# A change to a kernel

A Trainium2 kernel in raw Bass. Each change is traced through the code before it is run; then its result is given, and at the end why.

## The inputs

From the reference program:

~~~python
kernel_name = 'mk_early_fusion_d1_tok_img768_r4_7822e2'
~~~

The reference program's inputs, by name, type and shape:

~~~text
x: float32 [32, 3, 224, 224]
txt: float32 [32, 128, 192]
L0_tok_W_lin: float32 [192, 768]
L0_tok_b_lin: float32 [192]
L0_tok_cls_token: float32 [1, 192]
L0_attn_qkv_w: float32 [3, 192, 192]
L0_attn_c_proj_w: float32 [192, 192]
L0_ffn_shared_gate: float32 [192, 384]
L0_ffn_shared_up: float32 [192, 384]
L0_ffn_shared_down: float32 [384, 192]
L0_ffn_routed_gate: float32 [3, 192, 384]
L0_ffn_routed_up: float32 [3, 192, 384]
L0_ffn_routed_down: float32 [3, 384, 192]
L0_ffn_router_w: float32 [192, 3]
L0_ffn_routing_bias: float32 [3]
~~~

## The kernel

This version passes the check below. Parts that the changes do not touch are left out, as marked.

~~~python
from contextlib import ExitStack
import concourse.bass as bass
from concourse import mybir
F32 = mybir.dt.float32
F32R = mybir.dt.float32r
I32 = mybir.dt.int32
ALU = mybir.AluOpType
ACT = mybir.ActivationFunctionType
AX_X = mybir.AxisListType.X
BATCH, CHANNELS, IMAGE = 32, 3, 224
GRID = 14
PATCH = IMAGE // GRID
PATCH_DIM = CHANNELS * PATCH * PATCH
PATCHES = GRID * GRID
TXT, DIM = 128, 192
HEADS, HEAD_DIM = 12, 16
EXPERTS, INNER = 3, 384
FFNS = EXPERTS + 1
TOKENS = 1 + PATCHES + TXT
LN_EPS, RMS_EPS, ATTN_SCALE = 1e-5, 1.1920928955078125e-07, 0.12
RSQRT_MAGIC = 0x5F3759DF
RSQRT_STEPS = 11
P = 128
H = 64
KT = PATCH_DIM // P
TILES = 3
SEEN = 1 + PATCHES
SEEN1 = SEEN - P
TXT1 = P - SEEN1
REAL2 = TXT - TXT1
COLS2 = REAL2 + 1
COLS = 2 * P + COLS2
COLS1 = COLS - P
TILE_AT = [0, P, 2 * P]
TILE_COLS = [P, P, COLS2]
QK = 2 * DIM
REST = DIM - P
WIDE = DIM + REST
BLOCKS = DIM // H
PAIRS = HEADS // 2
GROUP = 4
GROUPS = HEADS // GROUP
SLOT = 32
HALF_V = DIM // 2
QV = DIM + HALF_V
P_LAST = COLS
P_MID = COLS + COLS2
P_COLS = P_MID + COLS1
W_QKV, W_PROJ = 0, 3 * DIM
W_ROWS = 4 * DIM
R_COLS = EXPERTS + EXPERTS % 2
CHUNKS = INNER // P
UNITS = FFNS * CHUNKS
SUMS = 2 * FFNS
SPLIT_AT = [0, 4, 8, 10, 11, 12]
QKV_BANK = [6, 0, 2]
N2_BANK = [3, 0, 1]
VALUE_BANK = [2, 3, 0]
KEEP_BANK = [6, 7, 2, 3, 6, 7]
XT_BANK, YT_BANK, EMBED_BANK, ROUTER_BANK, ROUTE_BANK, PROJ_BANK = 6, 4, 2, 0, 7, 0
SPLIT_PARTS = len(SPLIT_AT) - 1
START_EMBED_BANK, START_XT_BANK = [EMBED_BANK, 4], [XT_BANK, 4]
START_QKV_BANK = [QKV_BANK, [0, 4, 2]]
START_SCORE_BANK = [0, 4]
START_KEEP_BANK = [KEEP_BANK, [6, 7, 3, 6, 7, 3]]
class Signal:
    def __init__(self, sem, per_batch):
        self.sem, self.per_batch = sem, per_batch
    def at(self, batch, count):
        return self.per_batch * batch + count
def later(batch):
    return not (isinstance(batch, int) and batch == 0)
def build(nc, xp, txt, w_tok, bias, w_a, w_b, w_ffn, w_route, w_down, b_router, rot_cos, rot_sin,
          mask, identity, out):
    with ExitStack() as ctx:
        def sb(name, shape, dt=F32):
            return ctx.enter_context(nc.sbuf_tensor(name, shape, dt))
        def signal(name, per_batch):
            return Signal(ctx.enter_context(nc.semaphore(name)), per_batch)
        def f32(view):
            return view.bitcast(F32)
        ident = sb("ident", [P, P])
        ident_r = sb("ident_r", [P, P], F32R)
        bias_rows = sb("bias_rows", [P, 2, DIM])
        router_bias = sb("router_bias", [R_COLS, 1])
        cos_t = sb("cos_t", [P, TILES, 2 * HEAD_DIM])
        sin_t = sb("sin_t", [P, TILES, HEAD_DIM])
        causal = sb("causal", [P, P])
        power = sb("power", [P, 3, TILES])
        w_tok_s = sb("w_tok_s", [P, KT, DIM])
        wa_hi = sb("wa_hi", [P, W_ROWS], F32R)
        wa_lo = sb("wa_lo", [P, W_ROWS], F32R)
        wb = sb("wb", [P, W_ROWS], F32R)
        wf = sb("wf", [P, UNITS, BLOCKS, 2, P], F32R)
        wr = sb("wr", [P, BLOCKS, R_COLS], F32R)
        w_down_s = sb("w_down_s", [P, UNITS, DIM])
        x_s = sb("x_s", [P, KT, SEEN])
        h0 = sb("h0", [P, TILES, DIM])
        stats = sb("stats", [P, TILES, 6])
        mean_var = sb("mean_var", [P, TILES, 2])
        rstd = sb("rstd", [P, 4, TILES])
        rows = sb("rows", [P, TILES, BLOCKS, 2, H])
        xt = sb("xt", [P, 4, COLS], F32R)
# ... lines 104 to 112 left out
        probs = sb("probs", [P, HEADS, P_COLS])
        y_cols = sb("y_cols", [P, GROUPS, COLS])
        y_wide = sb("y_wide", [P, TILES, WIDE])
        row_sum = sb("row_sum", [P, TILES, HEADS])
# ... lines 117 to 122 left out
        route = sb("route", [P, 8, TILES, EXPERTS])
        tanh_g = sb("tanh_g", [P, 2, COLS])
        gated = sb("gated", [P, 2, COLS])
        ht = sb("ht", [P, UNITS, COLS])
        o = sb("o", [P, TILES, DIM])
        squares = sb("squares", [P, TILES * QK])
        warm = sb("warm", [P, TILES])
        wide = rows[:].rearrange("p t b a d -> p t (b a d)")[:, :, 0:WIDE]
        ps = ctx.enter_context(nc.psum_tensor("ps", [P, 8, 512], F32))
        GATE, UP = (2, 4, 6), (3, 5, 7)
        s_const = ctx.enter_context(nc.semaphore("constants_loaded"))
        s_bias = ctx.enter_context(nc.semaphore("bias_rows_loaded"))
        s_txt0 = ctx.enter_context(nc.semaphore("first_text_loaded"))
        s_x1 = ctx.enter_context(nc.semaphore("second_image_loaded"))
        s_rows_high = ctx.enter_context(nc.semaphore("rows_high"))
        s_main = ctx.enter_context(nc.semaphore("n1_main_applied"))
        s_ffn_high = ctx.enter_context(nc.semaphore("ffn_high"))
        s_v1 = ctx.enter_context(nc.semaphore("second_v_evicted"))
        s_tok = ctx.enter_context(nc.semaphore("embed_weights_loaded"))
        s_rows = ctx.enter_context(nc.semaphore("raw_rows_loaded"))
        s_ffn = [ctx.enter_context(nc.semaphore(f"raw_ffn_{j}_loaded")) for j in range(SPLIT_PARTS)]
        s_down = ctx.enter_context(nc.semaphore("raw_down_loaded"))
        s_rows_split = ctx.enter_context(nc.semaphore("rows_split"))
        s_ffn_split = ctx.enter_context(nc.semaphore("ffn_split"))
        s_clear = ctx.enter_context(nc.semaphore("buffers_cleared"))
        s_power = ctx.enter_context(nc.semaphore("power_kept"))
        s_halve = ctx.enter_context(nc.semaphore("down_halved"))
# ... lines 150 to 156 left out
        qkv_done = signal("qkv_done", TILES)
        qk_turned = signal("qk_turned", 2 * GROUPS)
        score_done = signal("score_done", 2 * PAIRS)
        value_done = signal("value_done", GROUPS)
        y_turned = signal("y_turned", 1)
        yt_turned = signal("yt_turned", 2)
        proj_done = signal("proj_done", 2)
        n2_turned = signal("n2_turned", BLOCKS)
        unit_done = signal("unit_done", UNITS)
        down_done = signal("down_done", SUMS)
        router_done = signal("router_done", 1)
# ... lines 168 to 173 left out
        qk_hi = signal("qk_hi", 2)
        qt_kept = signal("qt_kept", GROUPS)
        exp_done = signal("exp_done", 2 * PAIRS)
        y_kept = signal("y_kept", GROUPS)
        yt_hi = signal("yt_hi", 2)
        n2_applied = signal("n2_applied", 1)
        xt2_hi = signal("xt2_hi", BLOCKS)
        route_exp = signal("route_exp", 1)
        tanh_done = signal("tanh_done", UNITS)
        h0_ready = signal("h0_ready", 2)
        n1_moments = signal("n1_moments", 1)
# ... lines 185 to 191 left out
        qk_lo = signal("qk_lo", 2)
        kt_kept = signal("kt_kept", GROUPS)
        masked = signal("masked", 2 * PAIRS)
        y_ready = signal("y_ready", 1)
# ... lines 196 to 200 left out
        xt2_lo = signal("xt2_lo", BLOCKS)
        route_seen = signal("route_seen", 1)
        gate_used = signal("gate_used", UNITS)
        h_ready = signal("h_ready", UNITS)
        summed = signal("summed", SUMS)
        stats_chain = signal("stats_chain", 1)
        rms_chain = signal("rms_chain", 2 + RSQRT_STEPS)
        row_chain = signal("row_chain", 2)
        stats2_chain = signal("stats2_chain", 1)
        pick_chain = signal("pick_chain", 7)
        def shaped(view, dims, offset=0):
            return bass.AP(view.tensor, view.offset + offset, [list(view.ap[0]), *dims])
        def accumulator(e, t):
            return ps[0:TILE_COLS[t], (6 if e == 1 else 4) + t // 2, (t % 2) * DIM:(t % 2 + 1) * DIM]
        def split_part(split, high):
            s = 0 if high == (split is q_split) else 1
            return shaped(split[:], [[4 * HEAD_DIM, TILES * PAIRS], [4, HEAD_DIM], [1, 2]], 2 * s)
        def rotated_part(a):
            return shaped(rotated[:], [[2 * HEAD_DIM, TILES * PAIRS], [2, HEAD_DIM], [1, 2]],
                          a * TILES * DIM)
        def qkv_part(t, at, width, bank=QKV_BANK):
            return ps[:, bank[t]:bank[t] + 2, at:at + width]
# ... lines 223 to 232 left out
        def turns(engine, turn, last=BATCH - 2):
            with engine.Fori(2, last) as i:
                turn(i, True, True, True, True)
            for i in range(last, BATCH + 1):
                turn(i, i + 2 < BATCH, i + 1 < BATCH, i < BATCH, True)
        @block.sync
        def _(sp):
# ... lines 240 to 259 left out
            def double_rows(m, kept):
                done = qk_doubled[m].sem
                sp.dma_start(f32(qt[1 - kept:P:2, m, :]), f32(qt[kept:P:2, m, :])).then_inc(done, 16)
                sp.dma_start(f32(kt[1 - kept:P:4, m, :]), f32(kt[kept + 2:P:4, m, :])).then_inc(done, 16)
                sp.dma_start(f32(kt[3 - kept:P:4, m, :]), f32(kt[kept:P:4, m, :])).then_inc(done, 16)
            def turn(i, E, L, A, F):
                b0, b1, b2, b3 = i + 2, i + 1, i, i - 1
                if L:
                    if A:
                        sp.wait_ge(h1_ready.sem, h1_ready.at(b2, 1))
                    sp.wait_ge(h0_ready.sem, h0_ready.at(b1, 2))
                    sp.wait_ge(txt_loaded.sem, txt_loaded.at(b1 - 1, 32))
                    sp.dma_start(residual[:], h0[:]).then_inc(res_copied.sem, 16)
                if E:
# ... lines 274 to 276 left out
                    sp.dma_start(h0[0:REAL2, 2, :], txt[b0, TXT1:TXT, :]).then_inc(txt_loaded.sem, 16)
                if E and not (isinstance(i, int) and b0 + 1 >= BATCH):
                    sp.wait_ge(embedded.sem, embedded.at(b0, 1))
                    sp.dma_start(x_s[:], xp[b0 + 1]).then_inc(x_loaded.sem, 16)
                if L:
                    for g in range(GROUPS):
                        sp.wait_ge(qt_kept.sem, qt_kept.at(b1, g + 1))
                        sp.wait_ge(kt_kept.sem, kt_kept.at(b1, g + 1))
                        double_rows(2 * g, 0)
                        double_rows(2 * g + 1, 1)
# ... lines 287 to 290 left out
            def double_all(b):
                for g in range(GROUPS):
                    sp.wait_ge(qt_kept.sem, qt_kept.at(b, g + 1))
                    sp.wait_ge(kt_kept.sem, kt_kept.at(b, g + 1))
                    double_rows(2 * g, 0)
                    double_rows(2 * g + 1, 1)
# ... lines 297 to 314 left out
        def _(pe):
            def mm(dst, lhs, rhs, first, last):
                return nc.tensor.matmul(dst, lhs, rhs, start=first, stop=last)
            def turned(dst, src, n):
                return nc.tensor.transpose(dst, src, ident[0:n, 0:n])
            def tile_cols(t):
                return slice(TILE_AT[t], TILE_AT[t] + TILE_COLS[t])
            def split_by_rows(dst, act_t, cols, w0, w1):
                w = slice(w0, w1)
                dst = dst[0:cols.stop - cols.start]
                mm(dst, act_t[:, 0, cols], wa_hi[:, w], True, False)
                mm(dst, act_t[:, 0, cols], wa_lo[:, w], False, False)
                mm(dst, act_t[:, 1, cols], wa_hi[:, w], False, False)
                mm(dst, act_t[:, 2, cols], wb[:, w], False, False)
                return mm(dst, act_t[:, 3, cols], wb[:, w], False, True)
            def turn_wide(half, wide, bank, done):
                for t in range(TILES):
                    n = TILE_COLS[t]
                    last = turned(ps[:, bank + half, tile_cols(t)], wide[0:n, t, half * P:half * P + P], n)
                last.then_inc(done.sem, 1)
            def embed_from(x, bank):
                for t, n in enumerate((P, SEEN1)):
                    for j in range(KT):
                        last = mm(ps[0:n, bank, t * DIM:(t + 1) * DIM], x[:, j, t * P:t * P + n],
                                  w_tok_s[:, j, :], j == 0, j == KT - 1)
                last.then_inc(embedded.sem, 1)
            def embed(b):
                pe.wait_ge(x_loaded.sem, x_loaded.at(b - 1, 16))
                embed_from(x_s, EMBED_BANK)
            def unit(k, b, L, A):
                if k == 0:
                    pe.wait_ge(xt2_hi.sem, xt2_hi.at(b, BLOCKS))
                    pe.wait_ge(xt2_lo.sem, xt2_lo.at(b, BLOCKS))
                    if L:
                        pe.wait_ge(h0_ready.sem, h0_ready.at(b + 2, 2))
                    if A:
                        pe.wait_ge(qt_kept.sem, qt_kept.at(b + 1, 2))
                        pe.wait_ge(kt_kept.sem, kt_kept.at(b + 1, 2))
                elif k == 1:
                    if later(b):
                        pe.wait_ge(summed.sem, summed.at(b - 1, SUMS))
                elif k == 2:
                    if A:
                        pe.wait_ge(qt_kept.sem, qt_kept.at(b + 1, GROUPS))
                        pe.wait_ge(kt_kept.sem, kt_kept.at(b + 1, GROUPS))
                    pe.wait_ge(route_seen.sem, route_seen.at(b, 1))
                else:
                    pe.wait_ge(h_ready.sem, h_ready.at(b, k - 2))
                for j in range(BLOCKS):
                    for w, x in ((0, 0), (0, 1), (1, 0)):
                        first, last = j + w + x == 0, j == BLOCKS - 1 and w == 1
                        mm(ps[:, GATE[k % 3], 0:COLS], wf[0:H, k, j, w, :], xt2[0:H, j, x, :], first, last)
                        done = mm(ps[:, UP[k % 3], 0:COLS], wf[H:P, k, j, w, :], xt2[H:P, j, x, :], first, last)
                done.then_inc(unit_done.sem, 1)
            def score(n, b, F):
                p = n // 2
                if n:
                    pe.wait_ge(exp_done.sem, exp_done.at(b, n))
                elif F:
                    pe.wait_ge(route_exp.sem, route_exp.at(b - 1, 1))
                if n % 2 == 0:
                    pe.wait_ge(qk_doubled[p].sem, qk_doubled[p].at(b, 48))
                score_products(n, 0)
            def score_products(n, bank):
                p = n // 2
                for j in range(2):
                    r = slice(H * j, H * j + H)
                    if n % 2 == 0:
                        mm(ps[:, bank + j, 0:COLS], kt[r, p, 0:P], qt[r, p, :], True, True)
                    else:
                        last = mm(ps[:, bank + j, 0:COLS1], kt[r, p, P:2 * P], qt[r, p, P:COLS], True, True)
                if n % 2 == 0:
                    for j in range(2):
                        r = slice(H * j, H * j + H)
                        last = mm(ps[0:COLS2, bank + j, P_LAST:P_MID], kt[r, p, tile_cols(2)], qt[r, p, tile_cols(2)], True, True)
                last.then_inc(score_done.sem, 1)
            def start_score(n):
                if n < 2:
                    pe.wait_ge(squared.sem, squared.at(1, n + 1))
                else:
                    pe.wait_ge(exp_done.sem, exp_done.at(0, n - 1))
                if n % 2 == 0:
                    pe.wait_ge(qk_doubled[n // 2].sem, qk_doubled[n // 2].at(0, 48))
                score_products(n, START_SCORE_BANK[n % 2])
            def value(g, b, F):
                if g == 0:
                    pe.wait_ge(v_kept.sem, v_kept.at(b, TILES))
                    if F:
                        pe.wait_ge(h_ready.sem, h_ready.at(b - 1, UNITS - 2))
                elif g == 2:
                    pe.wait_ge(exp_done.sem, exp_done.at(b, 2 * PAIRS))
                pe.wait_ge(masked.sem, masked.at(b, 4 * g + 4))
                for t in range(TILES):
                    k = REAL2 if t == 2 else P
                    at = [0, P_MID, P_LAST][t]
                    for j in range(GROUP):
                        head, at_head = GROUP * g + j, GROUP * g + 2 * (j % 2) + j // 2
                        last = mm(ps[SLOT * j:SLOT * j + SLOT, VALUE_BANK[g], TILE_AT[t]:COLS], v_ones[0:k, head // 6, t, head % 6, :],
                                  probs[0:k, at_head, at:at + COLS - TILE_AT[t]], t == 0, t == TILES - 1)
                last.then_inc(value_done.sem, 1)
            def norm1_turn(b, F, bank=XT_BANK):
                pe.wait_ge(n1_applied.sem, n1_applied.at(b, 1))
                if F:
                    pe.wait_ge(h_ready.sem, h_ready.at(b - 2, UNITS))
                for half in range(2):
                    turn_wide(half, wide, bank, n1_turned)
            def y_to_rows(b):
                pe.wait_ge(y_kept.sem, y_kept.at(b, GROUPS))
                for t in range(TILES):
                    n = TILE_COLS[t]
                    for g in range(GROUPS):
                        last = turned(ps[0:n, t, g * P:(g + 1) * P], y_cols[:, g, tile_cols(t)], P)
                last.then_inc(y_turned.sem, 1)
            def project_qkv(t, b, A, bank=QKV_BANK):
                if t == 0:
                    pe.wait_ge(xt_hi.sem, xt_hi.at(b, 2))
                    pe.wait_ge(xt_lo.sem, xt_lo.at(b, 2))
                    if A:
                        pe.wait_ge(y_ready.sem, y_ready.at(b - 1, 1))
                split_by_rows(ps[:, bank[t], 0:QV], xt, tile_cols(t), W_QKV, W_QKV + QV)
                split_by_rows(ps[:, bank[t] + 1, 0:QV], xt, tile_cols(t), W_QKV + QV,
                              W_QKV + 2 * QV).then_inc(qkv_done.sem, 1)
            def y_to_cols(b, F):
                pe.wait_ge(y_ready.sem, y_ready.at(b, 1))
                if F:
                    pe.wait_ge(summed.sem, summed.at(b - 1, 2))
                for half in range(2):
                    turn_wide(half, y_wide, YT_BANK, yt_turned)
            def project_y(b):
                pe.wait_ge(yt_hi.sem, yt_hi.at(b, 2))
                pe.wait_ge(yt_lo.sem, yt_lo.at(b, 2))
                for t in range(TILES):
                    last = split_by_rows(ps[:, PROJ_BANK + t // 2, (t % 2) * DIM:(t % 2 + 1) * DIM], xt, tile_cols(t),
                                         W_PROJ, W_PROJ + DIM)
                    if t:
                        last.then_inc(proj_done.sem, 1)
            def norm2_turn(b):
                pe.wait_ge(n2_applied.sem, n2_applied.at(b, 1))
                for j in range(BLOCKS):
                    for t in range(TILES):
                        n = TILE_COLS[t]
                        x = rows[0:n, t, j].rearrange("p a d -> p (a d)")
                        last = turned(ps[:, N2_BANK[j], tile_cols(t)], x, n)
                    last.then_inc(n2_turned.sem, 1)
            def qk_turn(n, b, E, A):
                bank = KEEP_BANK[n]
                if n < 2:
                    pe.wait_ge(qk_lo.sem, qk_lo.at(b, n + 1))
                elif n == 2:
                    if E:
                        pe.wait_ge(h0_ready.sem, h0_ready.at(b + 1, 2))
                elif n == 3:
                    if A:
                        pe.wait_ge(xt2_lo.sem, xt2_lo.at(b - 1, 1))
                elif n == 4:
                    pe.wait_ge(qt_kept.sem, qt_kept.at(b, 1))
                elif n == 5:
                    pe.wait_ge(kt_kept.sem, kt_kept.at(b, 1))
                qk_group(n, bank)
            def qk_group(n, bank):
                g = n // 2
                for t in range(TILES):
                    c, at = TILE_COLS[t], t * PAIRS + 2 * g
                    x = (q_split, k_split)[n % 2][0:c, at:at + 2].rearrange("p h d s b -> p (h d s b)")
                    last = nc.tensor.transpose(ps[:, bank, tile_cols(t)].bitcast(F32R), x, ident_r[0:c, 0:c])
                last.then_inc(qk_turned.sem, 1)
            def router(b):
                pe.wait_ge(xt2_hi.sem, xt2_hi.at(b, BLOCKS))
                pe.wait_ge(xt2_lo.sem, xt2_lo.at(b, BLOCKS))
                for j in range(BLOCKS):
                    for x in range(2):
                        last = mm(ps[0:R_COLS, ROUTER_BANK, 0:COLS], wr[:, j, :], xt2[:, j, x, :],
                                  j + x == 0, j + x == BLOCKS)
                last.then_inc(router_done.sem, 1)
            def route_turn(b):
                pe.wait_ge(route_exp.sem, route_exp.at(b, 1))
                for t in range(TILES):
                    last = turned(ps[:, ROUTE_BANK, t * P:(t + 1) * P], route_e[:, t * P:(t + 1) * P], P)
                last.then_inc(route_turned.sem, 1)
            def down(e, t, b):
                if t == 0 and e == 0:
                    pe.wait_ge(h_ready.sem, h_ready.at(b, UNITS))
                for c in range(CHUNKS):
                    last = mm(accumulator(e, t), ht[:, CHUNKS * e + c, tile_cols(t)], w_down_s[:, CHUNKS * e + c, :],
                              c == 0, c == CHUNKS - 1)
                if t:
                    last.then_inc(down_done.sem, 1)
            def turn(i, E, L, A, F):
                b0, b1, b2, b3 = i + 2, i + 1, i, i - 1
                for k in range(UNITS):
                    if F:
                        unit(k, b3, L, A)
                    if F and k == 0:
                        if A:
                            pe.wait_ge(kt_kept.sem, kt_kept.at(b2, GROUPS))
                        route_turn(b3)
                    if A:
                        score(k, b2, F)
                if A:
                    for g in range(GROUPS):
                        value(g, b2, F)
                if F:
                    down(0, 0, b3)
                if A:
                    y_to_rows(b2)
                if L:
                    norm1_turn(b1, F)
                if F:
                    down(0, 1, b3)
                    down(0, 2, b3)
                if L:
                    for t in range(TILES):
                        project_qkv(t, b1, A)
                if A:
                    y_to_cols(b2, F)
                if F and L:
                    pe.wait_ge(squared.sem, squared.at(b1, 1))
                if F:
                    for t in range(TILES):
                        down(1, t, b3)
                if A and L:
                    pe.wait_ge(squared.sem, squared.at(b1, 2))
                if A:
                    project_y(b2)
                if F:
                    pe.wait_ge(summed.sem, summed.at(b3, 2))
                    for t in range(TILES):
                        down(2, t, b3)
                if L:
                    pe.wait_ge(squared.sem, squared.at(b1, 3))
                if E:
                    embed(b0)
                if A:
                    norm2_turn(b2)
                if F:
                    pe.wait_ge(summed.sem, summed.at(b3, 6))
                    down(3, 0, b3)
                    down(3, 1, b3)
                if L:
                    if F:
                        pe.wait_ge(summed.sem, summed.at(b3, 4))
                    for n in range(2 * GROUPS):
                        qk_turn(n, b1, E, A)
                if F:
                    down(3, 2, b3)
                if A:
                    router(b2)
            def start_qk_turn(n, b):
                bank = START_KEEP_BANK[b][n]
                if n < 2:
                    pe.wait_ge(qk_lo.sem, qk_lo.at(b, n + 1))
                elif b and n == 3:
                    pe.wait_ge(qt_kept.sem, qt_kept.at(1, 1))
                elif n == 4:
                    pe.wait_ge((kt_kept if b else qt_kept).sem, qt_kept.at(b, 1))
                elif n == 5:
                    pe.wait_ge((qt_kept if b else kt_kept).sem, qt_kept.at(b, 2 if b else 1))
                qk_group(n, bank)
            pe.wait_ge(s_clear, 2)
# ... lines 574 to 586 left out
            norm1_turn(1, False, START_XT_BANK[1])
            for n in range(2 * GROUPS):
                start_qk_turn(n, 0)
            for t in range(TILES):
                if t == 2:
                    pe.wait_ge(qt_kept.sem, qt_kept.at(0, 2))
                    pe.wait_ge(kt_kept.sem, kt_kept.at(0, 2))
                project_qkv(t, 1, False, START_QKV_BANK[1])
            for n in range(2 * PAIRS):
                start_score(n)
            pe.wait_ge(squared.sem, squared.at(1, TILES))
            for g in range(GROUPS):
                value(g, 0, False)
            y_to_rows(0)
            for n in range(3):
                start_qk_turn(n, 1)
            y_to_cols(0, False)
            for n in range(3, 2 * GROUPS):
                start_qk_turn(n, 1)
            project_y(0)
            embed(2)
            pe.wait_ge(qt_kept.sem, qt_kept.at(1, GROUPS))
            pe.wait_ge(kt_kept.sem, kt_kept.at(1, GROUPS))
            norm2_turn(0)
            router(0)
# ... lines 612 to 617 left out
        def _(act):
            def copy(dst, src):
                return nc.scalar.activation(dst, src, ACT.Copy)
            def scaled(dst, src, coef, t):
                return nc.scalar.activation(dst, src, ACT.Identity, bias=coef[:, 3, t:t + 1], scale=coef[:, 0, t:t + 1])
            def tanh(k, b):
                act.wait_ge(unit_done.sem, unit_done.at(b, k + 1))
                if k >= 2:
                    act.wait_ge(gate_used.sem, gate_used.at(b, k - 1))
                nc.scalar.activation(tanh_g[:, k % 2, :], ps[:, GATE[k % 3], 0:COLS], ACT.Tanh,
                                     scale=0.5).then_inc(tanh_done.sem, 1)
            def exp(n, b, bank=0):
                p = 2 * (n // 2)
                act.wait_ge(score_done.sem, score_done.at(b, n + 1))
                if n % 2 == 0:
                    dst, src = probs[:, p:p + 2, 0:P_MID], ps[:, bank:bank + 2, 0:P_MID]
                else:
                    dst, src = probs[:, p:p + 2, P_MID:P_COLS], ps[:, bank:bank + 2, 0:COLS1]
                nc.scalar.activation(dst, src, ACT.Exp, scale=ATTN_SCALE).then_inc(exp_done.sem, 1)
            def keep_high(h, dst, bank, turned, b, done):
                act.wait_ge(turned.sem, turned.at(b, h + 1))
                copy(dst, ps[:, bank, 0:COLS]).then_inc(done.sem, 1)
            def turn(i, E, L, A, F):
                b0, b1, b2, b3 = i + 2, i + 1, i, i - 1
                for k in range(UNITS):
                    if F:
                        tanh(k, b3)
                    if A:
                        exp(k, b2)
                    if L and k >= 6:
                        t = (k - 6) // 2
                        if k == 6:
# ... lines 650 to 652 left out
                        else:
                            last = scaled(wide[:, t, DIM:WIDE], h0[:, t, P:DIM], rstd, t)
                        if k == UNITS - 1:
                            last.then_inc(n1_applied.sem, 1)
                if A:
                    for g in range(GROUPS):
                        act.wait_ge(value_done.sem, value_done.at(b2, g + 1))
                        copy(y_cols[:, g, :], ps[:, VALUE_BANK[g], 0:COLS]).then_inc(y_kept.sem, 1)
                if L:
                    for h in range(2):
                        keep_high(h, xt[:, 2 * h, :], XT_BANK + h, n1_turned, b1, xt_hi)
                    for t in range(TILES):
                        act.wait_ge(qkv_done.sem, qkv_done.at(b1, t + 1))
# ... lines 666 to 672 left out
                if A:
                    for h in range(2):
                        keep_high(h, xt[:, 2 * h, :], YT_BANK + h, yt_turned, b2, yt_hi)
                    act.wait_ge(n2_ready.sem, n2_ready.at(b2, 1))
                    for t in range(TILES):
                        twice = shaped(h1[:], [[H, BLOCKS], [0, 2], [1, H]], t * DIM)
# ... lines 679 to 684 left out
                if A:
                    for j in range(BLOCKS):
                        keep_high(j, xt2[:, j, 0, :], N2_BANK[j], n2_turned, b2, xt2_hi)
                if L:
                    for g in range(GROUPS):
                        act.wait_ge(qk_turned.sem, qk_turned.at(b1, 2 * g + 1))
                        twice = shaped(ps[:], [[0, 2], [1, COLS]], KEEP_BANK[2 * g] * 512)
                        copy(qt[:, 2 * g:2 * g + 2, :], twice).then_inc(qt_kept.sem, 1)
                if A:
                    act.wait_ge(router_done.sem, router_done.at(b2, 1))
                    nc.scalar.activation(route_e[0:R_COLS, 0:COLS], ps[0:R_COLS, ROUTER_BANK, 0:COLS], ACT.Exp, scale=-1.0,
                                         bias=router_bias[:, 0:1]).then_inc(route_exp.sem, 1)
            def start_norm1(b):
                act.wait_ge(n1_ready.sem, n1_ready.at(b, 1))
                if b:
                    act.wait_ge(n1_turned.sem, n1_turned.at(0, 2))
                for t in range(TILES):
                    scaled(wide[:, t, 0:DIM], start_h[b][:, t, :], rstd, t).then_inc(s_main, 1)
                act.wait_ge(s_main, TILES * (b + 1))
                copy(wide[:, :, DIM:WIDE], wide[:, :, P:DIM]).then_inc(n1_applied.sem, 1)
# ... lines 705 to 717 left out
            def start_qk_high(b):
                for a, split in enumerate((q_split, k_split)):
                    act.wait_ge(rot_ready.sem, rot_ready.at(b, a + 1))
                    copy(split_part(split, True), rotated_part(a)).then_inc(qk_hi.sem, 1)
            def start_keep_q(g, b):
                act.wait_ge(qk_turned.sem, qk_turned.at(b, 2 * g + 1))
                twice = shaped(ps[:], [[0, 2], [1, COLS]], START_KEEP_BANK[b][2 * g] * 512)
                copy(qt[:, 2 * g:2 * g + 2, :], twice).then_inc(qt_kept.sem, 1)
# ... lines 726 to 742 left out
            start_qk_high(0)
            for g in range(GROUPS):
                start_keep_q(g, 0)
            act.wait_ge(qk_lo.sem, qk_lo.at(0, 2))
# ... lines 747 to 750 left out
            start_qk_high(1)
            for g in range(GROUPS):
                act.wait_ge(value_done.sem, value_done.at(0, g + 1))
                copy(y_cols[:, g, :], ps[:, VALUE_BANK[g], 0:COLS]).then_inc(y_kept.sem, 1)
# ... lines 755 to 760 left out
            for h in range(2):
                keep_high(h, xt[:, 2 * h, :], YT_BANK + h, yt_turned, 0, yt_hi)
            start_keep_q(2, 1)
            act.wait_ge(n2_ready.sem, n2_ready.at(0, 1))
# ... lines 765 to 771 left out
            act.wait_ge(s_halve, 1)
            nc.scalar.activation(route_e[0:R_COLS, 0:COLS], ps[0:R_COLS, ROUTER_BANK, 0:COLS], ACT.Exp, scale=-1.0,
                                 bias=router_bias[:, 0:1]).then_inc(route_exp.sem, 1)
            turn(1, True, True, True, True)
            turns(act, turn)
        @block.gpsimd
        def _(pool):
            def mask_last(p, b):
                pool.wait_ge(exp_done.sem, exp_done.at(b, 2 * p + 1))
                d = probs[0:REAL2, 2 * p:2 * p + 2, P_LAST:P_MID]
                nc.gpsimd.tensor_tensor(d, d, shaped(causal[0:REAL2], [[0, 2], [1, COLS2]]), ALU.mult).then_inc(masked.sem, 1)
            def mask_full(p, b):
                pool.wait_ge(exp_done.sem, exp_done.at(b, 2 * p + 2))
                d = shaped(probs[:], [[P_COLS, 2], [P_MID, 2], [1, P]], 2 * p * P_COLS)
                nc.gpsimd.tensor_tensor(d, d, shaped(causal[:], [[0, 2], [0, 2], [1, P]]), ALU.mult).then_inc(masked.sem, 1)
            def inverse_root(b, moments, mv, coef, root, ready):
                pool.wait_ge(moments.sem, moments.at(b, 1))
                nc.gpsimd.tensor_tensor(coef[:, 1, :], mv[:, :, 1], power[:, 0, :], ALU.add).then_inc(root.sem, 1)
                pool.wait_ge(root.sem, root.at(b, 1))
                nc.gpsimd.tensor_tensor(coef[:, 0, :], coef[:, 1, :], power[:, 1, :], ALU.pow).then_inc(root.sem, 1)
                pool.wait_ge(root.sem, root.at(b, 2))
                nc.gpsimd.tensor_tensor(coef[:, 2, :], mv[:, :, 0], coef[:, 0, :], ALU.mult).then_inc(root.sem, 1)
                pool.wait_ge(root.sem, root.at(b, 3))
                nc.gpsimd.tensor_tensor(coef[:, 3, :], coef[:, 2, :], power[:, 2, :], ALU.mult).then_inc(ready.sem, 1)
            def turn(i, E, L, A, F):
                for p in range(PAIRS):
                    if A:
                        mask_last(p, i)
                        mask_full(p, i)
                    if L and p == 1:
                        inverse_root(i + 1, n1_moments, mean_var, rstd, n1_root, n1_ready)
                if A:
                    inverse_root(i, n2_moments, mean_var2, rstd2, n2_root, n2_ready)
            for n, value in enumerate((LN_EPS, -0.5, -1.0)):
                nc.gpsimd.memset(power[:, n, :], value).then_inc(s_power, 1)
            pool.wait_ge(s_power, 3)
            for b in range(2):
                inverse_root(b, n1_moments, mean_var, rstd, n1_root, n1_ready)
            for p in range(PAIRS):
                mask_last(p, 0)
                mask_full(p, 0)
            inverse_root(0, n2_moments, mean_var2, rstd2, n2_root, n2_ready)
            turn(1, True, True, True, True)
            turns(pool, turn)
        @block.vector
        def _(dve):
            v = nc.vector
            def gate(k, b):
                dve.wait_ge(tanh_done.sem, tanh_done.at(b, k + 1))
                v.scalar_tensor_tensor(out=gated[:, k % 2, :], in0=tanh_g[:, k % 2, :], scalar=1.0,
                                       in1=ps[:, GATE[k % 3], 0:COLS], op0=ALU.add, op1=ALU.mult).then_inc(gate_used.sem, 1)
            def up(k, b):
                dve.wait_ge(gate_used.sem, gate_used.at(b, k + 1))
                v.tensor_tensor(ht[:, k, :], gated[:, k % 2, :], ps[:, UP[k % 3], 0:COLS], ALU.mult).then_inc(h_ready.sem, 1)
            def sum_up(n, b):
                e = n // 2
                dve.wait_ge(down_done.sem, down_done.at(b, n + 1))
                if n == 0 and later(b):
                    dve.wait_ge(stored.sem, stored.at(b - 1, 32))
                if e:
                    dve.wait_ge(summed.sem, summed.at(b, n - 1))
                for t in ((0, 1), (2,))[n % 2]:
                    c, d = TILE_COLS[t], accumulator(e, t)
                    if e == 0:
                        last = v.tensor_tensor(o[0:c, t, :], d, h1[0:c, t, :], ALU.add)
                    else:
                        last = v.scalar_tensor_tensor(out=o[0:c, t, :], in0=d, scalar=route[0:c, 6, t, e - 1:e],
                                                      in1=o[0:c, t, :], op0=ALU.mult, op1=ALU.add)
                last.then_inc(summed.sem, 1)
            def embed_sum(b):
                dve.wait_ge(res_copied.sem, res_copied.at(b - 2, 16))
                dve.wait_ge(n1_applied.sem, n1_applied.at(b - 1, 1))
                bias_sum(b, h0, EMBED_BANK)
            def bias_sum(b, h, bank):
                dve.wait_ge(embedded.sem, embedded.at(b, 1))
                for t, n in enumerate((P, SEEN1)):
                    v.tensor_tensor(h[0:n, t, :], ps[0:n, bank, t * DIM:(t + 1) * DIM],
                                    bias_rows[0:n, t, :], ALU.add).then_inc(h0_ready.sem, 1)
            def moments(x, st, chain, b, coef, mv, done):
                for t in range(TILES):
                    last = v.bn_stats(st[:, t, :], x[:, t, :])
                last.then_inc(chain.sem, 1)
                dve.wait_ge(chain.sem, chain.at(b, 1))
                v.tensor_copy(coef[:, 2, 0:1], st[:, 0, 0:1])
                for t in range(TILES):
                    last = v.bn_aggr(mv[:, t, :], st[:, t, :])
                last.then_inc(done.sem, 1)
            def keep_low(h, dst, hi, bank, high, b, low):
                dve.wait_ge(high.sem, high.at(b, h + 1))
                v.tensor_tensor(dst, ps[:, bank, 0:COLS], f32(hi), ALU.subtract).then_inc(low.sem, 1)
            half = HEAD_DIM // 2
            def norm2_low(j, b):
                keep_low(j, xt2[:, j, 1, :], xt2[:, j, 0, :], N2_BANK[j], xt2_hi, b, xt2_lo)
            def rotate(t, b):
                rot = shaped(rotated[:], [[TILES * DIM, 2], [2 * HEAD_DIM, PAIRS], [1, 2 * HEAD_DIM]], t * DIM)
                dve.wait_ge(qk_kept.sem, qk_kept.at(b, t + 1))
                for a in range(2):
                    s = shaped(sin_t[:], [[0, 2], [0, PAIRS], [1, half]], t * HEAD_DIM + a * half)
                    cross = shaped(crossed[:], [[TILES * DIM // 2, 2], [HEAD_DIM, PAIRS], [1, half]],
                                   t * DIM // 2 + a * half)
                    v.tensor_tensor(cross, rot[:, :, :, HEAD_DIM * (1 - a):HEAD_DIM * (1 - a) + half], s,
                                    ALU.mult).then_inc(rot_crossed.sem, 1)
                c = shaped(cos_t[:], [[0, 2], [0, PAIRS], [1, 2 * HEAD_DIM]], t * 2 * HEAD_DIM)
                dve.wait_ge(rot_crossed.sem, rot_crossed.at(b, 2 * t + 2))
                v.tensor_tensor(rot, rot, c, ALU.mult).then_inc(rot_scaled.sem, 1)
            def rms_sum(b):
                dve.wait_ge(squared.sem, squared.at(b, TILES))
                src = shaped(squares[:], [[2 * HEAD_DIM, TILES * HEADS], [1, 2], [2, HEAD_DIM]])
                dst = shaped(rms[:, 1, :], [[2, TILES * HEADS], [1, 2]])
                v.tensor_reduce(dst, src, AX_X, ALU.add).then_inc(rms_chain.sem, 1)
            def rotate_add(b):
                r = shaped(rotated[:], [[2 * HEAD_DIM, TILES * HEADS], [HEAD_DIM, 2], [1, half]])
                cr = shaped(crossed[:], [[HEAD_DIM, TILES * HEADS], [half, 2], [1, half]])
                dve.wait_ge(rot_scaled.sem, rot_scaled.at(b, TILES))
                v.tensor_tensor(r, r, cr, ALU.add).then_inc(rot_added.sem, 1)
# ... lines 887 to 902 left out
            def rms_scale(a, b):
                if a == 0:
                    dve.wait_ge(rot_added.sem, rot_added.at(b, 1))
                    dve.wait_ge(rms_chain.sem, rms_chain.at(b, 2 + RSQRT_STEPS))
                scale = shaped(rms[:, 0, :], [[2, TILES * PAIRS], [0, HEAD_DIM], [1, 2]], a * TILES * HEADS)
                v.tensor_tensor(rotated_part(a), rotated_part(a), scale, ALU.mult).then_inc(rot_ready.sem, 1)
            def low_part(a, b):
                dve.wait_ge(qk_hi.sem, qk_hi.at(b, a + 1))
                split = (q_split, k_split)[a]
                v.tensor_tensor(split_part(split, False), rotated_part(a), f32(split_part(split, True)),
                                ALU.subtract).then_inc(qk_lo.sem, 1)
            def keep_k(g, b, bank=KEEP_BANK):
                dve.wait_ge(qk_turned.sem, qk_turned.at(b, 2 * g + 2))
                twice = shaped(ps[:], [[0, 2], [1, COLS]], bank[2 * g + 1] * 512)
                v.tensor_copy(kt[:, 2 * g:2 * g + 2, :], twice).then_inc(kt_kept.sem, 1)
            def divide_rows(b):
                dve.wait_ge(y_turned.sem, y_turned.at(b, 1))
                yr = ps[:, 0:TILES, 0:QK].rearrange("p t (h s) -> p t h s", h=HEADS)
                v.reciprocal(row_sum[:, 0:2, :], yr[:, 0:2, :, HEAD_DIM]).then_inc(row_chain.sem, 1)
                v.reciprocal(row_sum[0:COLS2, 2, :], yr[0:COLS2, 2, :, HEAD_DIM]).then_inc(row_chain.sem, 1)
                dve.wait_ge(row_chain.sem, row_chain.at(b, 2))
                for at, first in ((0, 0), (DIM, P // HEAD_DIM)):
                    n = HEADS - first
                    last = v.tensor_tensor(y_wide[:, :, at:at + n * HEAD_DIM].rearrange("p t (h d) -> p t h d", h=n),
                                           yr[:, :, first:HEADS, 0:HEAD_DIM],
                                           shaped(row_sum[:], [[HEADS, TILES], [1, n], [0, HEAD_DIM]], first), ALU.mult)
                last.then_inc(y_ready.sem, 1)
            def add_residual(b):
                if later(b):
                    dve.wait_ge(res_copied.sem, res_copied.at(b - 1, 16))
                dve.wait_ge(proj_done.sem, proj_done.at(b, 1))
                v.tensor_tensor(h1[:, 0:2].rearrange("p t d -> p (t d)"), ps[:, PROJ_BANK, 0:QK],
                                residual[:, 0:2].rearrange("p t d -> p (t d)"), ALU.add)
                dve.wait_ge(proj_done.sem, proj_done.at(b, 2))
                v.tensor_tensor(h1[:, 2], ps[:, PROJ_BANK + 1, 0:DIM], residual[:, 2], ALU.add).then_inc(h1_ready.sem, 1)
            def route_sum(b):
                dve.wait_ge(route_turned.sem, route_turned.at(b, 1))
                e = shaped(ps[:], [[P, TILES], [1, EXPERTS]], ROUTE_BANK * 512)
                v.tensor_scalar(route[:, 1], e, 1.0, None, ALU.add).then_inc(route_seen.sem, 1)
            def route_pick(n, b):
                s = [route[:, 2, :, e] for e in range(EXPERTS)]
                keep = [route[:, 3, :, e] for e in range(EXPERTS)]
                m = [route[:, 4, :, e] for e in range(EXPERTS)]
                if n == 0:
                    dve.wait_ge(route_seen.sem, route_seen.at(b, 1))
                    last = v.reciprocal(route[:, 2], route[:, 1])
                else:
                    dve.wait_ge(pick_chain.sem, pick_chain.at(b, n))
                if n == 1:
                    v.tensor_tensor(m[0], s[1], s[2], ALU.min)
                    v.tensor_tensor(m[1], s[1], s[0], ALU.is_gt)
                    v.tensor_tensor(m[2], s[0], s[1], ALU.min)
                    last = v.tensor_tensor(keep[1], s[1], s[2], ALU.is_ge)
                elif n == 2:
                    v.tensor_tensor(keep[0], s[0], m[0], ALU.is_ge)
                    v.tensor_tensor(keep[1], keep[1], m[1], ALU.max)
                    last = v.tensor_tensor(keep[2], s[2], m[2], ALU.is_gt)
                elif n == 3:
                    last = v.tensor_tensor(route[:, 5], route[:, 2], route[:, 3], ALU.mult)
                elif n == 4:
                    last = v.tensor_reduce(route[:, 4, :, 0], route[:, 5], AX_X, ALU.add)
                elif n == 5:
                    last = v.reciprocal(route[:, 4, :, 1], route[:, 4, :, 0])
                elif n == 6:
                    total = shaped(route[:, 4, :, 1:2], [[EXPERTS, TILES], [0, EXPERTS]])
                    last = v.tensor_tensor(route[:, 6], route[:, 5], total, ALU.mult)
                last.then_inc(pick_chain.sem, 1)
            def turn(i, E, L, A, F):
                b0, b1, b2, b3 = i + 2, i + 1, i, i - 1
                if F and later(b3):
                    sum_up(6, b3 - 1)
                    sum_up(7, b3 - 1)
                if F:
                    route_sum(b3)
                for k in range(UNITS):
                    if F:
                        gate(k, b3)
                        up(k, b3)
                    if k == 1 and L:
                        dve.wait_ge(txt_loaded.sem, txt_loaded.at(b1 - 1, 32))
                        dve.wait_ge(h0_ready.sem, h0_ready.at(b1, 2))
                        moments(h0, stats, stats_chain, b1, rstd, mean_var, n1_moments)
                if F:
                    for n in range(7):
                        route_pick(n, b3)
                if A:
                    divide_rows(b2)
                if L:
                    for h in range(2):
                        keep_low(h, xt[:, 2 * h + 1, :], xt[:, 2 * h, :], XT_BANK + h, xt_hi, b1, xt_lo)
                if F:
                    sum_up(0, b3)
                    sum_up(1, b3)
                if L:
                    for t in range(TILES):
                        rotate(t, b1)
                if A:
                    for h in range(2):
                        keep_low(h, xt[:, 2 * h + 1, :], xt[:, 2 * h, :], YT_BANK + h, yt_hi, b2, yt_lo)
                if L:
                    rms_sum(b1)
                    for n in range(5):
                        rms_step(n, b1)
                if A:
                    add_residual(b2)
                    dve.wait_ge(h1_ready.sem, h1_ready.at(b2, 1))
                    moments(h1, stats2, stats2_chain, b2, rstd2, mean_var2, n2_moments)
                if L:
                    for n in range(5, 1 + RSQRT_STEPS):
                        rms_step(n, b1)
                if F:
                    for n in range(2, 6):
                        sum_up(n, b3)
                if L:
                    rotate_add(b1)
                    for a in range(2):
                        rms_scale(a, b1)
                    low_part(0, b1)
                    low_part(1, b1)
                if E:
                    embed_sum(b0)
                if A:
                    norm2_low(0, b2)
                if L:
                    keep_k(0, b1)
                if A:
                    norm2_low(1, b2)
                    norm2_low(2, b2)
                if L:
                    keep_k(1, b1)
                    keep_k(2, b1)
            def split_ffn(j):
                u = slice(SPLIT_AT[j], SPLIT_AT[j + 1])
                dve.wait_ge(s_ffn_high, j + 1)
                v.tensor_tensor(wf[:, u, :, 1, :], raw_f[j], f32(wf[:, u, :, 0, :]), ALU.subtract).then_inc(s_ffn_split, 1)
            def start_root(b):
                rms_sum(b)
                for n in range(1 + RSQRT_STEPS):
                    rms_step(n, b)
                rotate_add(b)
                for a in range(2):
                    rms_scale(a, b)
            v.memset(residual[:], 0.0)
            v.memset(h0[:], 0.0).then_inc(s_clear, 1)
            v.memset(ps[:, EMBED_BANK], 0.0).then_inc(s_clear, 1)
            v.memset(ps[:, 0:EMBED_BANK], 0.0)
            v.memset(ps[:, EMBED_BANK + 1:8], 0.0).then_inc(s_clear, 1)
            v.memset(v_ones[:], 1.0)
            v.memset(row_sum[:], 1.0)
# ... lines 1052 to 1076 left out
            for h in range(2):
                keep_low(h, xt[:, 2 * h + 1, :], xt[:, 2 * h, :], START_XT_BANK[1] + h, xt_hi, 1, xt_lo)
            for g in range(GROUPS):
                keep_k(g, 0)
            split_ffn(0)
# ... lines 1082 to 1090 left out
            for h in range(2):
                keep_low(h, xt[:, 2 * h + 1, :], xt[:, 2 * h, :], YT_BANK + h, yt_hi, 0, yt_lo)
            keep_k(1, 1, START_KEEP_BANK[1])
            keep_k(2, 1, START_KEEP_BANK[1])
# ... lines 1095 to 1108 left out
def kernel(x, txt, L0_tok_W_lin, L0_tok_b_lin, L0_tok_cls_token, L0_attn_qkv_w, L0_attn_c_proj_w,
# ... lines 1110 to 1120 left out
    bias = np.stack([np.tile(b_lin, (P, 1)), np.tile(b_lin, (P, 1))], axis=1)
# ... lines 1122 to 1130 left out
    w_ffn = np.stack([gates, ups]).reshape(2, FFNS, BLOCKS, H, CHUNKS, P).transpose(0, 3, 1, 4, 2, 5)
    w_ffn = w_ffn.reshape(P, UNITS, BLOCKS, P)
    w_route = np.concatenate([np.asarray(L0_ffn_router_w), np.zeros((DIM, R_COLS - EXPERTS), np.float32)], axis=1)
    w_route = w_route.reshape(BLOCKS, H, R_COLS).transpose(1, 0, 2)
    w_route = np.concatenate([w_route, w_route], axis=0)
    b_router = np.concatenate([np.asarray(L0_ffn_routing_bias), np.zeros(R_COLS - EXPERTS, np.float32)])
    downs = np.concatenate([np.asarray(L0_ffn_shared_down)[None], np.asarray(L0_ffn_routed_down)], axis=0)
    w_down = downs.reshape(UNITS, P, DIM).transpose(1, 0, 2)
    pos = (np.arange(P)[:, None] + P * np.arange(TILES)[None, :]).astype(np.float32)
    freqs = (np.float32(1.0 / 1024.0) ** np.linspace(0.0, 1.0, HEAD_DIM // 4, dtype=np.float32)).astype(np.float32)
# ... lines 1141 to 1156 left out
    for name, a in sent.items():
        a = np.ascontiguousarray(a)
        arrays[f"in_{name}"] = a
        args[name] = nc.dram_tensor(f"in_{name}", a.shape, mybir.dt.from_np(a.dtype), kind="ExternalInput").ap()
    out = nc.dram_tensor("out_0", (BATCH, TOKENS, DIM), F32, kind="ExternalOutput").ap()
# ... lines 1162 to 1165 left out
~~~

## The check

Each version is built for the chip and then run in the instruction-level simulator with its race detector on. The run must end, and the outputs must be finite and agree with the reference within bounds. A version can fail by a data race, a semaphore race, a deadlock, NaN or inf, wrong values, a read of memory that it has not written, or a refusal by the build. The simulator fills memory that was never written with NaN and refuses most reads of bytes that still belong to an earlier tile.

## Change 1, to the kernel above

~~~diff
--- before.py
+++ after.py
@@ -57,7 +57,7 @@
 N2_BANK = [3, 0, 1]
 VALUE_BANK = [2, 3, 0]
 KEEP_BANK = [6, 7, 2, 3, 6, 7]
-XT_BANK, YT_BANK, EMBED_BANK, ROUTER_BANK, ROUTE_BANK, PROJ_BANK = 6, 4, 2, 0, 7, 0
+XT_BANK, YT_BANK, EMBED_BANK, ROUTER_BANK, ROUTE_BANK, PROJ_BANK = 6, 4, 2, 0, 5, 0
 SPLIT_PARTS = len(SPLIT_AT) - 1
 START_EMBED_BANK, START_XT_BANK = [EMBED_BANK, 4], [XT_BANK, 4]
 START_QKV_BANK = [QKV_BANK, [0, 4, 2]]
@@ -357,7 +357,6 @@
                     if A:
                         pe.wait_ge(qt_kept.sem, qt_kept.at(b + 1, GROUPS))
                         pe.wait_ge(kt_kept.sem, kt_kept.at(b + 1, GROUPS))
-                    pe.wait_ge(route_seen.sem, route_seen.at(b, 1))
                 else:
                     pe.wait_ge(h_ready.sem, h_ready.at(b, k - 2))
                 for j in range(BLOCKS):
@@ -488,6 +487,7 @@
                 last.then_inc(router_done.sem, 1)
             def route_turn(b):
                 pe.wait_ge(route_exp.sem, route_exp.at(b, 1))
+                pe.wait_ge(h_ready.sem, h_ready.at(b, UNITS - 1))
                 for t in range(TILES):
                     last = turned(ps[:, ROUTE_BANK, t * P:(t + 1) * P], route_e[:, t * P:(t + 1) * P], P)
                 last.then_inc(route_turned.sem, 1)
@@ -504,16 +504,13 @@
                 for k in range(UNITS):
                     if F:
                         unit(k, b3, L, A)
-                    if F and k == 0:
-                        if A:
-                            pe.wait_ge(kt_kept.sem, kt_kept.at(b2, GROUPS))
-                        route_turn(b3)
                     if A:
                         score(k, b2, F)
                 if A:
                     for g in range(GROUPS):
                         value(g, b2, F)
                 if F:
+                    route_turn(b3)
                     down(0, 0, b3)
                 if A:
                     y_to_rows(b2)
@@ -521,6 +518,7 @@
                     norm1_turn(b1, F)
                 if F:
                     down(0, 1, b3)
+                    pe.wait_ge(route_seen.sem, route_seen.at(b3, 1))
                     down(0, 2, b3)
                 if L:
                     for t in range(TILES):
@@ -972,8 +970,6 @@
                 if F and later(b3):
                     sum_up(6, b3 - 1)
                     sum_up(7, b3 - 1)
-                if F:
-                    route_sum(b3)
                 for k in range(UNITS):
                     if F:
                         gate(k, b3)
@@ -983,7 +979,8 @@
                         dve.wait_ge(h0_ready.sem, h0_ready.at(b1, 2))
                         moments(h0, stats, stats_chain, b1, rstd, mean_var, n1_moments)
                 if F:
-                    for n in range(7):
+                    route_sum(b3)
+                    for n in range(3):
                         route_pick(n, b3)
                 if A:
                     divide_rows(b2)
@@ -993,6 +990,8 @@
                 if F:
                     sum_up(0, b3)
                     sum_up(1, b3)
+                    for n in range(3, 7):
+                        route_pick(n, b3)
                 if L:
                     for t in range(TILES):
                         rotate(t, b1)
~~~

### Trace

1. The diff, hunk by hunk.
   - Constants: `ROUTE_BANK` goes from PSUM bank 7 to bank 5.
   - `unit`: the k == 2 branch loses its wait on `route_seen`.
   - `route_turn`: gains a wait on `h_ready.at(b, UNITS - 1)`.
   - PE `turn`: `route_turn(b3)` leaves k == 0, along with a wait on `kt_kept.at(b2, GROUPS)`, and now stands after `value`.
   - PE `turn`: a wait on `route_seen` is placed before `down(0, 2, b3)`.
   - DVE `turn`: `route_sum(b3)` moves behind the unit loop; picks 0 to 2 follow it.
   - DVE `turn`: picks 3 to 6 move behind `sum_up(1, b3)`; they touch `route` planes 2 to 6 and `pick_chain`.

2. Who else uses bank 5? `UP` is (3, 5, 7), so units 1, 4, 7 and 10 write it. `accumulator(e, t)` for e other than 1 uses bank 4 + t // 2, so t = 2 lands in bank 5, columns 0 to 191. `YT_BANK` is 4, so half 1 of `y_to_cols` also writes bank 5. The route transposes write columns 0 to 383.

3. Does the transpose meet a read of unit 10? UNITS is 12, so the new wait is `h_ready` at 12*b + 11, the increment of `up(10)`, which is the last reader of bank 5 in the loop. `up(11)` reads bank 7, and `gate(11)` and `tanh(11)` read bank 6. Bank 5 is free of readers at that point.

4. Who overwrites the route result? DVE reads it in `route_sum`, whose `v.tensor_scalar` increments `route_seen`. On PE, `down(0, 0)` and `down(0, 1)` write bank 4, `y_to_rows` writes banks 0 to 2, and `norm1_turn` writes 6 and 7. `down(0, 2)` is the first writer of bank 5 and stands behind `pe.wait_ge(route_seen.sem, ...)`. That line settles the bank. `down` starts its group with `c == 0` as start, so it overwrites and leftover transpose data adds nothing.

5. Removed waits. The `kt_kept` GROUPS wait protected bank 7 (`KEEP_BANK[5]`) from the old transpose. Bank 7 is now first written by unit 2, which keeps its own `qt_kept` and `kt_kept` GROUPS waits under A. Unit 0 keeps its count-2 waits for banks 2 and 3. The `route_seen` wait at unit 2 protected bank 7 from `UP[2]`, and nothing routed is there any more. `score(0)` reads `kt` only after `qk_doubled`, and SP issues those copies after the kept counts.

6. Is `route_e` overwritten too early? ACT writes it for b2 after `router_done(b2)`, which PE issues at the end of the turn, behind `route_turn(b3)`. The Trainium skill's TensorE page says matmuls complete in program order, so `router_done` implies that the transposes are finished.

7. Can the new order deadlock? PE at `route_turn` needs `up(10)`, which depends on units already issued. `down(0, 0)` needs `up(11)`. DVE then needs `route_turned`, issued by PE ahead of any wait on DVE work after the loop. `route_seen` comes before `divide_rows`. `sum_up(0)` and `sum_up(1)` need `down_done` 1 and 2, given by `down(0, 1)` and `down(0, 2)`, both past that wait. Picks 3 to 6 wait only on `pick_chain` 3 to 6, all own increments. No cycle appears.

8. Within the picks, is the chain whole? Pick 0 waits `route_seen`; pick n waits `pick_chain` at 7*b + n. Pick 3 waits count 3, given by pick 2. Internal order stands. The previous batch's last readers of `route[:, 6]`, `sum_up(6)` and `sum_up(7)`, run at the head of the turn, before the new pick 6.

9. Who orders pick 6 with its reader? Pick 6 writes `route[:, 6]` and brings `pick_chain` to 7*b + 7. The reader is `sum_up` with e at least 1: `scalar=route[0:c, 6, t, e - 1:e]`. No printed line waits for `pick_chain` count 7. `sum_up(2)` waits on `down_done.at(b, 3)` and `summed.at(b, 1)`. In the old order DVE ran pick 6, `sum_up(0)`, `sum_up(1)`, `sum_up(2)`: the wait on `summed` 1 named an instruction younger than pick 6 on the same in-order engine, so it covered pick 6. Now `sum_up(0)` is older than pick 6, and that wait says nothing about it.

10. Middle turn, i = 10, all flags true. Between pick 6 and `sum_up(2)` stand `rotate` with waits on `rot_crossed`, whose increments come from younger DVE instructions, and `moments` with its wait on `stats2_chain`. Those cover pick 6. First turn, i = 1: the same.

11. Last turns. `turns` runs `for i in range(last, BATCH + 1)` with flags `i + 2 < BATCH, i + 1 < BATCH, i < BATCH, True`. At i = 31, L is false and A is true: `add_residual` and `moments(h1, ...)` still follow pick 6, and the `stats2_chain` wait covers it. At i = 32, E, L and A are all false. DVE then runs `sum_up(0, 31)`, `sum_up(1, 31)`, picks 3 to 6, and directly `sum_up(2, 31)`.

12. Do that turn's waits close it indirectly? `down_done` at 8*31 + 3 comes from `down(1, 1, 31)`. Before it PE has waited on `h_ready`, `route_exp` and `route_seen`; the `squared` wait needs L and the `y_ready` wait needs A. PE's wait on `summed.at(b3, 2)` comes only before `down(2, ...)`, and it too is met by `sum_up(1)`, older than pick 6. So the wait of `sum_up(2)` can be met before pick 6 completes. Pick 6's own wait, `pick_chain` 6, covers nothing younger than pick 5.

13. Does same-engine order suffice? The Trainium skill's VectorE page says the drain does not make a same-engine read-after-write safe: a statistic used as the next instruction's per-partition scalar operand is read stale without a semaphore. This is that case: pick 6 writes the `[P, 1]` values that the very next compute instruction takes as `scalar`. The neighbouring code waits between every such dependent pair, for instance `gate_used` before `up`.

14. Weighing. The bank move, the PE waits and the liveness hold. The one open place is `route[:, 6]` in the turn i = 32, written by pick 6 and first read by `sum_up(2, 31)` with nothing ordering completion against the read. It is present by program text on every schedule. The values might even come out right in the simulator, but the race detector should name the pair. `rms_step` and parts of `turn` are left out; `rms_step` does not run in that turn. The forecast is a data race in SBUF on the last batch.

Verdict before the run: it fails with a data race (chance of passing: 8 in 100).

### Result

The version failed with a data race.

~~~text
RaceCondition: Single-core race (core 0)
READ(route) without proper synchronization with prior op WRITE(route) which is DVE instruction #3466, but this READ is only synchronized with DVE instructions through #3465.
Prior Instruction I-5120 : DVE TensorTensor wait:S[pick_chain]>=223 out=[dt.float32@route_set+54:[[72, 128], [1, 9]]] in=[dt.float32@route_set+45:[[72, 128], [1, 9]], dt.float32@route_set+37:[[72, 128], [3, 3], [0, 3]]] op=AluOpType.mult  update:S[pick_chain]++1
Current Instruction I-5123 : DVE TensorScalarPtr wait:S[summed]>=249 out=[dt.float32@o_set:[[576, 128], [1, 192]]] in=[dt.float32@ps_set+3072:[[4096, 128], [1, 192]], dt.float32@route_set+54:[[72, 128], [1, 1]], dt.float32@o_set:[[576, 128], [1, 192]]] op0=AluOpType.mult reverse0=False op1=AluOpType.add reverse1=False apply_transpose=False is_tensor_scalar_addr=False is_scalar_tensor_tensor=True is_tensor_tensor_scan=False negate_second_output=False 
~~~

## Trying a fix

Step 9, with steps 11 to 13, found this. The prior write is pick 6 of batch 31, whose wait is 7*31 + 6 = 223. The current read is `sum_up(2, 31)`, whose wait is 8*31 + 1 = 249. A wait for `pick_chain` count 7 is missing.

~~~diff
--- before.py
+++ after.py
@@ -827,4 +827,6 @@
                 if n == 0 and later(b):
                     dve.wait_ge(stored.sem, stored.at(b - 1, 32))
+                if n == 2:
+                    dve.wait_ge(pick_chain.sem, pick_chain.at(b, 7))
                 if e:
                     dve.wait_ge(summed.sem, summed.at(b, n - 1))
~~~

The wait for 7*b + 7 names pick 6's own increment, so `route[:, 6]` is complete before `sum_up(2)`, and the later sums stand behind it. Picks of the batch always come earlier on DVE, so no deadlock arises, and the next batch's increments follow the wait. The reported read lies near the end of batch 31, which leaves little room for a hidden fault. Chance of passing: 95 in 100.

The patched version passed the check.

The pass confirms that waiting for pick 6's own increment closes the reported race, and the race detector names no other pair; the patched version was not run on a chip. The patch cures the fault and keeps every line of the change. It changes no program order: pick 6 already stands before `sum_up(2)` on DVE, and in turns with `moments` another wait already covers pick 6.

## Why change 1 failed

The rule that decides the case is on the Trainium skill's VectorE page: the DRAIN between two instructions does not make a same-engine read-after-write safe, and a per-partition scalar operand taken from the preceding instruction was measured stale. Before the change, `sum_up(0)` followed pick 6, so the wait of `sum_up(2)` for its completion covered pick 6 as well. A chip would therefore be exposed too (not run).

The trace in hindsight. Steps 9, 11 and 12 decided it, with the right pair, batch and lost cover; the message confirms all three. One statement in step 7 is false. "both past that wait": `down(0, 1, b3)` stands before the wait on `route_seen`, and only `down(0, 2, b3)` stands after it. This makes no cycle. The patched version leaves the bank move and the PE waits as they were, so its pass settles, for the simulator, the doubts of steps 2 to 7. The finding did not rest on left-out lines.

To carry over. When DVE instructions are moved past one another, check for each dependent pair whether some wait after the producer and no later than the reader's own needs, directly or through other engines, an increment by the producer or by a DVE compute instruction after it. Do this also in the final turn, where the flags remove the work that supplied other waits.
